# A change to a kernel

A Trainium2 kernel in raw Bass. Each change is traced through the code before it is run; then its result is given, and at the end why.

## The inputs

From the reference program:

~~~python
kernel_name = 'mk_hybrid_d1_jaxref_r8_848a8b'
~~~

The reference program's inputs, by name, type and shape:

~~~text
L0_attn_a_x: float32 [4, 512, 256]
L0_attn_a_Wq: float32 [256, 256]
L0_attn_a_bq: float32 [256]
L0_attn_a_Wk: float32 [64, 256]
L0_attn_a_bk: float32 [64]
L0_attn_a_Wv: float32 [64, 256]
L0_attn_a_bv: float32 [64]
L0_attn_a_Wo: float32 [256, 256]
L0_attn_a_bo: float32 [256]
L0_attn_b_Wq: float32 [256, 256]
L0_attn_b_Wk: float32 [256, 256]
L0_attn_b_Wv: float32 [256, 256]
L0_attn_b_Wo: float32 [256, 256]
L0_attn_b_lambda_q1: float32 [8]
L0_attn_b_lambda_k1: float32 [8]
L0_attn_b_lambda_q2: float32 [8]
L0_attn_b_lambda_k2: float32 [8]
L0_attn_b_subln_weight: float32 [16]
L0_ffn_Wg: float32 [16, 256]
L0_ffn_W1: float32 [16, 176, 256]
L0_ffn_W3: float32 [16, 176, 256]
L0_ffn_W2: float32 [16, 256, 176]
L0_ffn_Ws1: float32 [352, 256]
L0_ffn_Ws3: float32 [352, 256]
L0_ffn_Ws2: float32 [256, 352]
~~~

## The kernel

This version passes the check below. Parts that the changes do not touch are left out, as marked.

~~~python
from contextlib import ExitStack
import math
import numpy as np
import concourse.bass as bass
from concourse import mybir
F32 = mybir.dt.float32
BF16 = mybir.dt.bfloat16
I32 = mybir.dt.int32
ACT = mybir.ActivationFunctionType
ALU = mybir.AluOpType
X = mybir.AxisListType.X
ds = bass.ds
P = 128
B, T, E = 4, 512, 256
TB = T // P
NT = B * TB
CE = E // P
G = 8
# ... lines 19 to 34 left out
MASK = -3.0e38
# ... lines 36 to 38 left out
TOPK = 4
TH = NT // 2
SLOTS = 48
# ... lines 42 to 54 left out
def build(nc, ins, out):
    ctx = ExitStack()
    with ctx:
# ... lines 58 to 80 left out
        xg = arena[:, o_g:o_w].rearrange("p (q e) -> p q e", q=4)
        xgT = arena[:, o_w:o_w + 512].rearrange("p (a c t) -> p a c t", a=2, c=CE)
        hs = arena[:, o_w + 512:o_w + 1024].rearrange("p (a i) -> p a i", a=2)
        hsT = arena[:, o_w + 1024:o_w + 1536].rearrange("p (a c t) -> p a c t", a=2, c=2)
        yt = arena[:, o_w + 1536:o_w + 2560].rearrange("p (q e) -> p q e", q=4)
        gate = arena[:, o_w + 2560:o_w + 2560 + 2 * INTER].rearrange("p (a i) -> p a i", a=2)
        r16 = arena[:, o_w:o_w + 2048].rearrange("p (a t i j) -> p a t i j", a=2, t=TB, i=NE)
        arena2 = sb("arena2", [P, 2 * 16 * T // 2])
        qT = arena2[:, 0:16 * T // 2].bitcast(BF16).rearrange("p (r t) -> p r t", r=16)
        kT = arena2[:, 16 * T // 2:].bitcast(BF16).rearrange("p (r t) -> p r t", r=16)
        w2 = arena2[:, :].rearrange("p (c e d) -> p c e d", c=2, e=NE)
        scratch = sb("scratch", [P, 3 * 320 + G * TB * 34 + T])
        def part(start, width):
            return scratch[:, start:start + width]
        oT_sb = part(960, T)
        bm2 = sb("bm2", [P, 16, 4])
        nm = sb("nm", [P, 2, TB, 16])
        nr = sb("nr", [P, 2, TB, 16])
        ms = sb("ms", [P, TB, 2, 3, 8], BF16)
        mT = sb("mT", [48, T], BF16)
        rec = sb("rec", [P, 2, 16])
        otmp = sb("otmp", [P, 2, 16, 16])
        osq = sb("osq", [P, 2, TB, 32])
        ss = sb("ss", [P, NT, 16])
        lam = sb("lam", [P, 8])
        lamv = sb("lamv", [P, 4, D])
        coef = sb("coef", [P, 16])
        mv = sb("mv", [P, NT, 2])
        bst = sb("bst", [P, 2, 6])
        px_b = sb("px_b", [P, 3])
        rstd = sb("rstd", [P, NT])
        nw = sb("nw", [P, 4, NT])
        xn = sb("xn", [P, TB, E])
        xnT2 = sb("xnT2", [P, 2, CE, T])
        xnT = xnT2[:, 0]
        c_f = sb("c_f", [P, 128 + 16 + 256 + TH + SLOTS + TOPK])
        c_b = sb("c_b", [P, 128 + 256 + 256 + 256], BF16)
        wqkv = sb("wqkv", [P, CE, 768])
        wo = sb("wo", [P, CE, E])
        bv = sb("bv", [P, 64])
        bo = sb("bo", [P, E])
        gsub = sb("gsub", [P, 16])
        wg = sb("wg", [P, CE, NE])
        y_flat = y_sb[:, :, :].rearrange("p t e -> p (t e)")
        gathered = [arena[:, o_x:o_s].rearrange("p (n e) -> p n e", e=E), y_sb]
        sil = sb("sil", [P, 2, T])
        hw = sb("hw", [P, 2, T])
        sc = part(0, 2 * TH * NE).rearrange("p (a t e) -> p a t e", a=2, t=TH)
        sx = part(256, TH * NE).rearrange("p (t e) -> p t e", t=TH)
        rank = part(384, TH * NE).rearrange("p (t e) -> p t e", t=TH)
        slot = part(512, TH * NE).rearrange("p (t e) -> p t e", t=TH)
        before = part(640, (TH + 1) * NE).rearrange("p (t e) -> p t e", t=TH + 1)
        s1 = part(784, 3 * TH).rearrange("p (a t) -> p a t", a=3)
        gm = part(808, TH * 4).rearrange("p (t g) -> p t g", t=TH)
        g4 = part(840, 2 * TH * 16).rearrange("p (a t i j) -> p a t i j", a=2, t=TH, i=4)
        g1 = part(1096, 3 * TH * 4).rearrange("p (a t g) -> p a t g", a=3, t=TH)
        nt = part(1192, 4 * NE).rearrange("p (a e) -> p a e", a=4)
        slot_f = part(1256, TH * TOPK).rearrange("p (t k) -> p t k", t=TH)
        tile_f = part(1288, SLOTS)
        pick = part(1336, 2 * TH * TOPK * NE).rearrange("p (a t k e) -> p a t k e", a=2, t=TH, k=TOPK)
        taken = sb("taken", [P, TH, NE], BF16)
        slot_i = sb("slot_i", [P, NT, TOPK], I32)
        wk = sb("wk", [P, NT, TOPK])
        tile_e = sb("tile_e", [P, NJ], I32)
        zero = hw[:, 0, 0:E]
        x_slots = [nc.dram_tensor(f"x_slots{h}", (SLOTS * P, E), F32).ap() for h in range(2)]
        q_d = {s: nc.dram_tensor("q_" + s, (B, 2, 6, P, T), BF16).ap() for s in "ab"}
        k_d = {s: nc.dram_tensor("k_" + s, (B, BLOCKS[s] - 2, 3, P, T), BF16).ap() for s in "ab"}
        y_slots = [nc.dram_tensor(f"y_slots{h}", (SLOTS * P, E), F32).ap() for h in range(2)]
        pair_ps = ctx.enter_context(nc.psum_tensor("pair_ps", [P, RINGP, 2, 512], F32))
        st_ps = pair_ps[:, 0:2].rearrange("p r a c -> p r (a c)")
        s_ps = pair_ps[:, 2]
        o_ps = ctx.enter_context(nc.psum_tensor("o_ps", [P, 512], F32))
        t_ps = ctx.enter_context(nc.psum_tensor("t_ps", [P, 512], F32))
        t_bf = t_ps[:, :].bitcast(BF16)
        ident_f = c_f[:, 0:128]
        o = 128
        low4 = c_f[:, o:o + 16]
        low16 = c_f[:, o + 16:o + 272]
        steps = c_f[:, o + 272:o + 272 + TH]
# ... lines 161 to 168 stand in the diff
            return st_ps[:, t % 2, t // 2 % 2 * 512:t // 2 % 2 * 512 + E]
        def logits_ps(hf):
            return s_ps[:, hf, 256 * hf:256 * hf + TH * NE]
        S = {}
        def sm(name):
            if name not in S:
                S[name] = sem(name)
            return S[name]
        def hold(eng, name, value):
            eng.wait_ge(sm(name), value)
            eng.sem_inc(sm("passed"), 1)
        def fill_at(kind, n, u):
            return 10 * n + 2 * u + (1 if kind == "S" else 0)
        def pair_at(kind, n, u):
            return fill_at(kind, n, u) % RINGP
        def first_units(s, b, k):
            spread = (0, 2, 3, 5, 6, 8, 9, 10, 12)
            late = (0, 0, 0, 0, 0, 0, 2, 4, 6)
            phase = b - (2 if s == "a" else 1)
            if phase < 0:
                return range(0)
            if phase == 0:
                return range(late[k], late[k + 1])
            return range(12 * phase - 6 + spread[k], 12 * phase - 6 + spread[k + 1])
        def rest_units(s):
            return range(18 if s == "a" else 30, SPAIRS * LOOK)
        def ahead(s, n):
            return n if s == "b" else 0
        def kept(s, i, n):
            per = 48 if i % 2 == 0 else 16
            return per * (n + (B if s == "b" and i < 3 else 0))
        def past(f, n):
            return n if f == "h" else 0
        block = ctx.enter_context(nc.Block())
        x_d = ins["x"].rearrange("b (t p) e -> p (b t) e", p=P)
        out_d = out.rearrange("b (t p) e -> p (b t) e", p=P)
        def sp_attn_weights(sp, s):
            n = s + "_w"
            if s == "a":
                sp.dma_start(wo[:], ins["a_wo"].rearrange("(c p) n -> p c n", p=P)).then_inc(sm("a_wo"), 16)
                sp.dma_start(bo[:], ins["a_bo"].partition_broadcast(P)).then_inc(sm("a_wo"), 16)
            else:
                sp.dma_start(wqkv[:], ins["b_wqkv"].rearrange("(c p) n -> p c n", p=P)).then_inc(sm(n), 16)
                sp.dma_start(gsub[:], ins["b_g"].partition_broadcast(P)).then_inc(sm(n), 16)
                for j, l in enumerate(("lq1", "lk1", "lq2", "lk2")):
                    sp.dma_start(lamv[:, j, :], ins["b_" + l].partition_broadcast(P)).then_inc(sm(n), 16)
        def sp_move_maxima(sp, s, hp):
            sp.wait_ge(sm(s + "_m_evac"), hp + 1)
            h0 = 8 * (hp % 2)
            for par in range(2):
                r = 64 * par + KQ
                sp.dma_start(qT[r:r + 3, h0:h0 + 8, :], mT[24 * par:24 * par + 24, :]).then_inc(sm(s + "_m_rows"), 16)
        def sp_stacks(sp, s, m, name):
            b, g = m // G, m % G
            for par in range(2):
                lo, h0 = 64 * par, 8 * par + 2 * (g % 4)
                q = q_d[s][b, g // 4].rearrange("a (d h) t -> (a d) (h t)", h=16)
                sp.dma_start(qT[lo:lo + KQ, 2 * g:2 * g + 2, :].rearrange("p r t -> p (r t)"),
                             q[:, h0 * T:(h0 + 2) * T]).then_inc(sm(name), 16)
                if s == "b":
                    k, dst, w = k_d[s][b, g // 4], kT[lo:lo + KQ, 2 * g:2 * g + 2, :], 2
                else:
                    k, dst, w, h0 = k_d[s][b, 0], kT[lo:lo + KQ, g:g + 1, :], 1, 8 * par + g
                k = k.rearrange("a (d h) t -> (a d) (h t)", h=16)[:, h0 * T:(h0 + w) * T]
                dst = dst.rearrange("p r t -> p (r t)")
                for r, rows in ((0, 24), (24, 16), (40, 8)):
                    sp.dma_start(dst[r:r + rows], k[0:rows]).then_inc(sm(name), 16)
        def sp_store_parts(sp, s, b):
            n = BLOCKS[s]
            for i in range(n):
                sp.wait_ge(sm(s + "_lo"), n * b + i + 1)
                if i % 2 == 0:
                    q = q_d[s][b, i // 2].rearrange("a p t -> p a t")
                    for part, a, m in ((0, 0, 3), (1, 3, 2), (2, 5, 1)):
                        sp.dma_start(q[:, a:a + m], parts[:, i, part].unsqueeze(1).to_broadcast([P, m, T]))\
                            .then_inc(sm(f"kept{i}"), 16)
                else:
                    sp.dma_start(k_d[s][b, i // 2].rearrange("a p t -> p a t"), parts[:, i]).then_inc(sm(f"kept{i}"), 16)
        def sp_attn(sp, s):
            sp_store_parts(sp, s, 0)
# ... lines 249 to 266 left out
            for n in range(SLOT_N - G):
# ... lines 268 to 271 left out
                if s == "a":
                    h, i = n // 12, n % 12
                    sp.dma_start(x_slots[h][i * 4 * P:(i + 1) * 4 * P, :].rearrange("(a p) e -> p a e", p=P),
                                 zero.unsqueeze(1).to_broadcast([P, 4, E])).then_inc(sm("slots_clear"), 16)
# ... lines 276 to 312 left out
        def _(sp):
# ... lines 314 to 317 left out
            sp.dma_start(y_flat[:, 0:896], ins["c_b"]).then_inc(sm("to_cast"), 16)
# ... lines 319 to 348 left out
        def pool_m_split(pool, s, hp):
# ... lines 350 to 353 left out
            ch(pool.tensor_copy(ms[:, :, :, 0, :], m))
            ch(pool.tensor_tensor(rest, m, ms[:, :, :, 0, :], ALU.subtract))
            ch(pool.tensor_copy(ms[:, :, :, 1, :], rest))
            pool.tensor_tensor(ms[:, :, :, 2, :], rest, ms[:, :, :, 1, :], ALU.subtract).then_inc(sm(s + "_m_split"), 1)
        def pool_causal(pool, s, n, u):
# ... lines 359 to 362 left out
            elif u < 4:
# ... lines 364 to 437 left out
        def act_v(act, b, u):
            t = TB * b + u
            act.wait_ge(sm("b_v"), t + 1)
            ps = pair_ps[:, 0, u % 2, 0:256].rearrange("p (g h c) -> p g h c", g=G, h=2)
            act.activation(v_all[:, :, t, 0:16], ps[:, :, 0, :], ACT.Copy)
            act.activation(v_all[:, :, t, 17:33], ps[:, :, 1, :], ACT.Copy).then_inc(sm("b_v_done"), 1)
        def act_block(act, s, b, i):
            j = BLOCKS[s] * b + i
            act.wait_ge(sm(s + "_pj"), j + 1)
            ps = pair_ps[:, 0, i % 2]
            if s == "a":
                if b > 0:
                    act.wait_ge(sm("a_lo"), 3 * b - 2 + i)
                act.activation(px[:, i], ps, ACT.Identity, bias=px_b[:, i:i + 1]).then_inc(sm("a_px"), 1)
# ... lines 452 to 455 left out
            else:
                if b > 0:
                    act.wait_ge(sm(f"kept{i}"), kept(s, i, b))
                act.activation(parts[:, i, 0], ps, ACT.Copy).then_inc(sm("b_hi"), 1)
# ... lines 460 to 642 left out
        def dve_prologue(dve, s):
# ... lines 644 to 651 left out
            if s == "a":
                dve.wait_ge(sm("to_cast"), 16)
                dve.tensor_copy(c_b[:], y_flat[:, 0:896]).then_inc(sm("cast"), 1)
# ... lines 655 to 672 left out
        def dve_max(dve, s, m, u, at):
# ... lines 674 to 676 left out
            src = pair_ps[:, at]
# ... lines 678 to 680 left out
            elif u < 4:
# ... lines 682 to 701 left out
        def dve_norm(dve, s, n):
# ... lines 703 to 705 left out
            if s == "a":
                ch = Chain(dve, sm("norm_chain"), n)
                ch(dve.reciprocal(rec[:, 0, :], o3[:, :, D]))
                dve.tensor_tensor(y_sb[:, b * TB:(b + 1) * TB, 32 * g:32 * g + 32].rearrange("p t (h d) -> p t h d", d=D),
                                  o3[:, :, 0:D].rearrange("p (t h) d -> p t h d", t=TB),
                                  rec[:, 0, :].rearrange("p (t h) -> p t h", t=TB).unsqueeze(3).to_broadcast([P, TB, HG, D]),
                                  ALU.mult).then_inc(sm("a_norm_done"), 1)
            else:
# ... lines 714 to 716 left out
                dve.tensor_tensor(otmp[:, n % 2], o3[:, :, 0:16], rec[:, 1, :].unsqueeze(2).to_broadcast([P, 16, 16]),
# ... lines 718 to 741 left out
        def dve_out(dve, s):
# ... lines 743 to 749 left out
            def prepare(t):
                if s == "a":
                    ch(dve.tensor_tensor(x_sb[:, t, :], x_sb[:, t, :], bo[:], ALU.add))
                else:
                    y = y_sb[:, t, :].rearrange("p (h c) -> p h c", h=16)
                    ch(dve.tensor_tensor(y, y, ss[:, t, :].unsqueeze(2).to_broadcast([P, 16, 16]), ALU.mult))
                    dve.tensor_tensor(y, y, gsub[:].unsqueeze(1).to_broadcast([P, 16, 16]), ALU.mult)\
# ... lines 757 to 768 left out
        def dve_ffn(dve, f):
# ... lines 770 to 774 left out
            def scores(hf):
# ... lines 776 to 779 left out
                dve.tensor_tensor(sx[:], lg, s1[:, 0, :].unsqueeze(2).to_broadcast([P, TH, NE]), ALU.subtract)\
# ... lines 781 to 784 left out
                ch(dve.tensor_tensor(w, w, s1[:, 2, :].unsqueeze(2).to_broadcast([P, TH, NE]), ALU.mult))
                ch(dve.tensor_reduce(gm[:], w.rearrange("p t (g e) -> p t g e", g=4), X, ALU.max))
                gj = gm[:].unsqueeze(2).to_broadcast([P, TH, 4, 4])
                gi = gm[:].unsqueeze(3).to_broadcast([P, TH, 4, 4])
                l4 = low4.unsqueeze(1).to_broadcast([P, TH, 16])
# ... lines 790 to 798 left out
                ch(dve.tensor_tensor(sv, w.rearrange("p t (g e) -> p t g e", g=4),
                                     g1[:, 1].unsqueeze(3).to_broadcast([P, TH, 4, 4]), ALU.mult))
                ch(dve.tensor_tensor(sv, sv, g1[:, 2].unsqueeze(3).to_broadcast([P, TH, 4, 4]), ALU.add))
            def ranks(h):
                part = sx[:, TB * h:TB * h + TB, :]
                sj = part.unsqueeze(2).to_broadcast([P, TB, NE, NE])
                si = part.unsqueeze(3).to_broadcast([P, TB, NE, NE])
# ... lines 806 to 808 left out
                ch(dve.tensor_tensor(f1, f1, low16.unsqueeze(1).to_broadcast([P, TB, 256]), ALU.mult))
# ... lines 810 to 813 left out
            def slots(hf):
# ... lines 815 to 822 left out
                ch(dve.tensor_tensor(c8, before[:, TH, :].unsqueeze(2).to_broadcast([P, NE, TH]),
                                     steps.unsqueeze(1).to_broadcast([P, NE, TH]), ALU.is_gt))
                ch(dve.tensor_reduce(nt[:, 0, :], c8, X, ALU.add))
                c16 = flat[:, 0:NE * NE].rearrange("p (i j) -> p i j", i=NE)
                ch(dve.tensor_tensor(c16, low16.rearrange("p (i j) -> p i j", i=NE),
                                     nt[:, 0, :].unsqueeze(1).to_broadcast([P, NE, NE]), ALU.mult))
# ... lines 829 to 832 left out
                ch(dve.tensor_tensor(slot[:], slot[:], nt[:, 3, :].unsqueeze(1).to_broadcast([P, TH, NE]), ALU.add))
            def assign(hf):
                flat = r16.rearrange("p a t i j -> p (a t i j)")
                sh = [P, TH, TOPK, NE]
                ch(dve.tensor_tensor(pick[:, 0], rank[:].unsqueeze(2).to_broadcast(sh),
                                     ranks_i.unsqueeze(1).unsqueeze(3).to_broadcast(sh), ALU.is_equal))
                ch(dve.tensor_tensor(pick[:, 1], pick[:, 0], slot[:].unsqueeze(2).to_broadcast(sh), ALU.mult))
                ch(dve.tensor_reduce(slot_f[:], pick[:, 1], X, ALU.add))
                dve.tensor_copy(slot_i[:, hf * TH:hf * TH + TH, :], slot_f[:]).then_inc(sm("e_slots"), 1)
                ch(dve.tensor_tensor(pick[:, 0], pick[:, 0], sc[:, hf].unsqueeze(2).to_broadcast(sh), ALU.mult))
                ch(dve.tensor_reduce(wk[:, hf * TH:hf * TH + TH, :], pick[:, 0], X, ALU.add))
                c48 = flat[:, 0:SLOTS * NE].rearrange("p (j e) -> p j e", e=NE)
                ch(dve.tensor_tensor(c48, tiles_i.unsqueeze(2).to_broadcast([P, SLOTS, NE]),
                                     nt[:, 2, :].unsqueeze(1).to_broadcast([P, SLOTS, NE]), ALU.is_ge))
# ... lines 847 to 944 left out
        def pe_v(pe, s, b, u):
# ... lines 946 to 950 left out
            elif b > 0:
# ... lines 952 to 965 left out
        def pe_piece(pe, s, b, k):
            if k == 0:
                pe_turn(pe, s, b, 0)
                pe_turn(pe, s, b, 1)
            elif k <= 2:
                pe_v(pe, s, b, k - 1)
                pe_turn(pe, s, b, k + 1)
            elif k == 3:
                pe_v(pe, s, b, 2)
                pe_v(pe, s, b, 3)
            elif k - 4 < BLOCKS[s]:
                pe_block(pe, s, b, k - 4)
        def pe_first_scores(pe, s, i):
            m, u = i // SPAIRS, i % SPAIRS
            if u == 0:
                pe_stack_in(pe, s, m)
            if i >= 2:
                pe.wait_ge(sm(s + "_max_done"), i - 1)
            pe_scores(pe, s, m, u, 1 + i % 2)
            if i == 5 * SPAIRS - 1:
                pe.wait_ge(sm(s + "_xnT"), NT)
                pe_m_tr(pe, s, 0)
        def pe_stack_in(pe, s, m):
            pe.wait_ge(sm(f"in{m % 2}"), IN_DMAS * (m // 2 + 1 + ahead(s, SLOT_N // 2)))
        def pe_prologue(pe, s):
            for b in range(B):
                for k in range(8):
                    pe_piece(pe, s, b, k)
                    for i in first_units(s, b, k):
                        pe_first_scores(pe, s, i)
            for i in rest_units(s):
                pe_first_scores(pe, s, i)
        def q_of(g, h, n, a, b_):
            r = 64 * (h % 2)
            return qT[r:r + n, 2 * g + h // 2, a:b_]
        def k_of(s, g, h, n, a, b_):
            r = 64 * (h % 2)
            return kT[r:r + n, (2 * g + h // 2) if s == "b" else g, a:b_]
        def pe_unit(pe, s, n, u):
            g = n % G
            at = pair_at("T", n, u)
            at = pair_ps[:, at]
            for part in range(1 if u < 2 else 2):
                for bank in range(2):
                    ps = at[:, bank]
                    if u < 2:
                        h = 2 * u + bank
                        mm = pe.matmul(ps, k_of(s, g, h, KM, 0, P), q_of(g, h, KM, 0, T), start=True, stop=True,
                                       skip_group_check=True)
                    elif u < 4:
                        h = 2 * (u - 2) + bank
                        if part == 0:
                            mm = pe.matmul(ps[:, P:T], k_of(s, g, h, KM, P, 2 * P), q_of(g, h, KM, P, T), start=True,
                                           stop=False, skip_group_check=True)
                        else:
                            mm = pe.matmul(ps[:, 0:P], k_of(s, g, h, KM, 3 * P, 4 * P), q_of(g, h, KM, 3 * P, T),
                                           start=False, stop=True, skip_group_check=True)
                    else:
                        h = 2 * part + bank
                        mm = pe.matmul(ps[:, 256 * part:256 * part + 256], k_of(s, g, h, KM, 2 * P, 3 * P),
                                       q_of(g, h, KM, 2 * P, T), start=part == 0, stop=part == 1, skip_group_check=True)
            mm.then_inc(sm(s + "_st_done"), 1)
        def pe_scores(pe, s, m, u, at):
            g = m % G
            at = pair_ps[:, at]
            for part in range(1 if u < 2 else 2):
                for bank in range(2):
                    ps = at[:, bank]
                    if u < 2:
                        h = 2 * u + bank
                        pe.matmul(ps, q_of(g, h, KQ, 3 * P, T), k_of(s, g, h, KQ, 0, T), start=True, stop=False,
                                  skip_group_check=True)
                    elif u < 4:
                        h = 2 * (u - 2) + bank
                        if part == 0:
                            pe.matmul(ps[:, 0:3 * P], q_of(g, h, KQ, 2 * P, 3 * P), k_of(s, g, h, KQ, 0, 3 * P),
                                      start=True, stop=False, skip_group_check=True)
                        else:
                            pe.matmul(ps[:, 3 * P:T], q_of(g, h, KQ, 0, P), k_of(s, g, h, KQ, 0, P), start=False,
                                      stop=False, skip_group_check=True)
                    else:
# ... lines 1047 to 1063 stand in the diff
            for i in range(TB):
                mm = pe.transpose(t_bf[0:48, i * P:(i + 1) * P], ms[:, i].rearrange("p a c r -> p (a c r)"), ident_b)
            mm.then_inc(sm(s + "_m_tr"), 1)
        def pe_pv(pe, s, n, j, last=False):
            b, g = n // G, n % G
            vw = 9 if s == "a" else 17
            for h in range(HG):
                v0 = 0 if s == "a" else 17 * (h // 2)
                if j == 0:
                    U, a, c = 5 * n + h // 2, 512 * (h % 2), 512
                elif j == 1:
                    U, a, c = 5 * n + 2 + h // 2, 512 * (h % 2) + P, 384
                elif j == 3:
                    U, a, c = 5 * n + 2 + h // 2, 512 * (h % 2), P
                else:
                    U, a, c = 5 * n + 4, 512 * (h % 2) + 256 * (h // 2), 256
                mm = pe.matmul(o_ps[32 * h:32 * h + vw, T - c:T], v_all[:, g, TB * b + j, v0:v0 + vw],
                               p_ring[:, U % RING, a:a + c], start=j == 0, stop=last, tile_position=(0, 32 * h),
                               skip_group_check=True)
            return mm
        def pe_pair_free(pe, s, kind, n, u):
            i = fill_at(kind, n, u) - RINGP
            while i >= 10 * LAST_S and i % 2 == 1:
                i -= RINGP
            if i == -RINGP:
                pe.wait_ge(sm("a_px" if s == "a" else "b_rest"), B * BLOCKS[s])
            elif i < 0:
                pe.wait_ge(sm(s + "_max_done"), SPAIRS * LOOK + i + 1)
            elif i % 2 == 0:
                pe.wait_ge(sm(s + "_exp_done"), UNITS * (i // 10) + i % 10 // 2 + 1)
            else:
                pe.wait_ge(sm(s + "_max_done"), SPAIRS * (i // 10 + LOOK) + i % 10 // 2 + 1)
        def pe_o_turn(pe, s, n):
            pe.wait_ge(sm(s + "_ot_evac"), n + 1)
            if n > 0:
                pe.wait_ge(sm(s + "_norm_done"), n)
            for i in range(TB):
                mm = pe.transpose(t_ps[:, i * P:(i + 1) * P], oT_sb[:, i * P:(i + 1) * P], ident_f)
            mm.then_inc(sm(s + "_otr_done"), 1)
        def pe_first_pv(pe, s, n):
            if n == 0:
                pe.wait_ge(sm("o_init"), 1 + ahead(s, 1))
                pe.wait_ge(sm(s + "_ones"), 1)
                pe.wait_ge(sm(s + "_v_done"), NT)
            pe.wait_ge(sm(s + "_masked"), 5 * n + 2)
            pe_pv(pe, s, n, 0).then_inc(sm(s + "_p_free"), 2)
        def pe_late_pv(pe, s, n, u):
            if u == 0:
                pe.wait_ge(sm(s + "_masked"), 5 * n + 4)
                pe_pv(pe, s, n, 1)
                pe_pv(pe, s, n, 3).then_inc(sm(s + "_p_free"), 2)
            else:
                pe.wait_ge(sm(s + "_masked"), 5 * n + 5)
                pe_pv(pe, s, n, 2, last=True).then_inc(sm(s + "_p_free"), 1)
        def pe_slot(pe, s, n):
            m_now = n % 4 == 3 and n + 1 < SLOT_N
            if n % 4 == 0:
                pe.wait_ge(sm(s + "_m_rows"), M_DMAS * (n // 4 + 1))
            for u in range(UNITS):
                pe_pair_free(pe, s, "T", n, u)
                pe_unit(pe, s, n, u)
                if n < LAST_S:
                    if u == 0:
                        pe_stack_in(pe, s, n + LOOK)
                    pe_pair_free(pe, s, "S", n, u)
                    pe_scores(pe, s, n + LOOK, u, pair_at("S", n, u))
                if u == 0 and m_now:
                    pe.wait_ge(sm(s + "_norm_done"), n - 1)
                    pe_m_tr(pe, s, (n + 1) // 4)
                if u < 2 and n > 0:
                    pe_late_pv(pe, s, n - 1, u)
                if u == 2 and n > 0:
                    if m_now:
                        pe.wait_ge(sm(s + "_m_evac"), (n + 1) // 4 + 1)
                    pe_o_turn(pe, s, n - 1)
                if u == 3:
                    pe_first_pv(pe, s, n)
        def pe_attn(pe, s):
            pe_prologue(pe, s)
            for n in range(SLOT_N):
# ... lines 1144 to 1170 left out
        def pe_ffn(pe, f):
# ... lines 1172 to 1193 left out
            def counts(hf):
                pe.wait_ge(sm("e_taken"), hf + 1 + past(f, 2))
                a = taken[:].rearrange("p t e -> p (t e)")
                pe.matmul(s_ps[:, 1, 0:P], upper, a, start=True, stop=True, skip_group_check=True)
                pe.matmul(s_ps[:, 1, P:2 * P], ones, a, start=False, stop=True, skip_group_check=True)\
# ... lines 1199 to 1207 left out
            def shared_out(k):
# ... lines 1209 to 1212 left out
                for u in range(TB):
                    mm = pe.matmul((t_ps if u < 2 else o_ps)[:, (u % 2) * E:(u % 2) * E + E],
                                   hw[0:m, k % 2, u * P:(u + 1) * P], ws2[0:m, c, :],
                                   start=c == 0 and u % 2 == 0, stop=c == 2, skip_group_check=True)
# ... lines 1217 to 1222 left out
                    counts(1)
                shared_out(k)
                if k + 2 < 3 * B:
                    shared_in(k + 2)
            def turn_in(j, q):
                hold(pe, f"load{q % 4}", 4 * (j - q % 4) + 16 + past(f, 16 * NJ // 4))
                for c in range(CE):
                    mm = pe.transpose((t_ps if q % 2 == 0 else o_ps)[:, c * P:(c + 1) * P],
                                      xg[:, q % 4, c * P:(c + 1) * P], ident_f)
                mm.then_inc(sm("e_x_tr"), 1)
            def expert(j):
                return pe.value_load(tile_e[0:1, ds(j, 1)], min_val=0, max_val=NE - 1)
            def first_layer(j, q, e):
                pe.wait_ge(sm("e_x_ev"), j + 1 + past(f, NJ))
                for c in range(CE):
                    mm = pe.matmul(s_ps[:, q % 2, 0:2 * INTER], xgT[:, q % 2, c, :],
                                   w13[:, c, ds(e, 1), :].rearrange("p a i -> p (a i)"), start=c == 0, stop=c == CE - 1)
                mm.then_inc(sm("e_h1"), 1)
            def turn_inner(j, q):
                pe.wait_ge(sm("e_hs"), j + 1 + past(f, NJ))
                for c in range(2):
                    mm = pe.transpose(st_ps[:, q % 2, c * P:(c + 1) * P], hs[:, q % 2, c * P:(c + 1) * P], ident_f)
                mm.then_inc(sm("e_h_tr"), 1)
            def second_layer(j, q, e):
                pe.wait_ge(sm("e_hT_ev"), j + 1 + past(f, NJ))
                for c in range(2):
                    mm = pe.matmul(st_ps[:, q % 2, 512:512 + E], hsT[:, q % 2, c, :],
                                   w2[:, c, ds(e, 1), :].rearrange("p a d -> p (a d)"), start=c == 0, stop=c == 1)
                mm.then_inc(sm("e_y_mm"), 1)
            pe.wait_ge(sm(f + "_we"), 4 * 16)
            pe.wait_ge(sm("e_hs0"), 1 + past(f, 1))
            turn_in(0, 0)
            turn_in(1, 1)
            first_layer(0, 0, expert(0))
            with pe.Fori(0, NJ // 8 - 1) as i:
                e = [expert(8 * i), expert(8 * i + 1)]
                for q in range(8):
                    j = 8 * i + q
                    turn_in(j + 2, q + 2)
                    turn_inner(j, q)
                    first_layer(j + 1, q + 1, e[q + 1])
                    if q < 7:
                        e.append(expert(j + 2))
                    second_layer(j, q, e[q])
            e = [expert(NJ - 8), expert(NJ - 7)]
            for q in range(8):
                j = NJ - 8 + q
                if q < 6:
                    turn_in(j + 2, q + 2)
                turn_inner(j, q)
                if q < 7:
                    first_layer(j + 1, q + 1, e[q + 1])
                if q < 6:
                    e.append(expert(j + 2))
                second_layer(j, q, e[q])
        @block.tensor
        def _(pe):
            pe.wait_ge(sm("consts"), 16)
            pe.wait_ge(sm("a_w"), 64)
            pe.wait_ge(sm("cast"), 1)
            pe_attn(pe, "a")
            pe_out(pe, "a")
            pe_ffn(pe, "f")
            pe.wait_ge(sm("b_w"), 112)
            pe_attn(pe, "b")
            pe_out(pe, "b")
            pe_ffn(pe, "h")
def constants():
    pos = np.arange(T, dtype=np.float32) + np.float32(1)
    theta = (10000.0 ** (-2.0 * np.arange(D // 2) / D)).astype(np.float32)
    ang = (pos[:, None] * theta[None, :]).astype(np.float32)
    cos, sin = np.cos(ang).T, np.sin(ang).T
    rows = np.arange(P) // 16
    rot = np.concatenate([cos[rows % 4], np.where(rows[:, None] < 4, -sin[rows % 4], sin[rows % 4])], 1)
    i4, i16 = np.arange(4), np.arange(NE)
    c_f = np.concatenate([
        np.eye(P),
        np.tile((i4[None, :] < i4[:, None]).reshape(1, -1), (P, 1)),
        np.tile((i16[None, :] < i16[:, None]).reshape(1, -1), (P, 1)),
        np.tile(np.concatenate([np.arange(TH) * P, np.arange(SLOTS), np.arange(TOPK)])[None, :], (P, 1))], 1)\
# ... lines 1303 to 1310 stand in the diff
    return ((4 * (4 * blk + gg) + 2 * pr + par) * D + d).reshape(-1)
def shared_k_rows():
    d, par, g = np.meshgrid(np.arange(D), np.arange(2), np.arange(G), indexing="ij")
    return (g * D + d).reshape(-1)
def kernel(L0_attn_a_x, L0_attn_a_Wq, L0_attn_a_bq, L0_attn_a_Wk, L0_attn_a_bk, L0_attn_a_Wv, L0_attn_a_bv,
           L0_attn_a_Wo, L0_attn_a_bo, L0_attn_b_Wq, L0_attn_b_Wk, L0_attn_b_Wv, L0_attn_b_Wo, L0_attn_b_lambda_q1,
           L0_attn_b_lambda_k1, L0_attn_b_lambda_q2, L0_attn_b_lambda_k2, L0_attn_b_subln_weight, L0_ffn_Wg,
           L0_ffn_W1, L0_ffn_W3, L0_ffn_W2, L0_ffn_Ws1, L0_ffn_Ws3, L0_ffn_Ws2):
    import concourse.bacc as bacc
    from concourse.bass_utils import run_bass_kernel_spmd as run
    n = np.asarray
    arrays = {
        "x": n(L0_attn_a_x),
        "a_wqkv": np.concatenate([n(L0_attn_a_Wq)[stack_rows(0)].T, n(L0_attn_a_Wk)[shared_k_rows()].T,
                                  n(L0_attn_a_Wq)[stack_rows(1)].T, n(L0_attn_a_Wv).T], 1),
        "a_bqk": np.stack([n(L0_attn_a_bq)[stack_rows(0)], n(L0_attn_a_bk)[shared_k_rows()],
                           n(L0_attn_a_bq)[stack_rows(1)]], 1),
        "a_bv": n(L0_attn_a_bv),
        "a_wo": n(L0_attn_a_Wo).T, "a_bo": n(L0_attn_a_bo),
        "b_wqkv": np.concatenate([w[stack_rows(i)].T for i in range(2) for w in (n(L0_attn_b_Wq), n(L0_attn_b_Wk))]
                                 + [n(L0_attn_b_Wv).T], 1),
        "b_wo": n(L0_attn_b_Wo).T, "b_g": n(L0_attn_b_subln_weight),
        "b_lq1": n(L0_attn_b_lambda_q1), "b_lk1": n(L0_attn_b_lambda_k1),
        "b_lq2": n(L0_attn_b_lambda_q2), "b_lk2": n(L0_attn_b_lambda_k2),
        "wg": n(L0_ffn_Wg).T,
        "w13": np.concatenate([n(L0_ffn_W1).transpose(2, 0, 1), n(L0_ffn_W3).transpose(2, 0, 1)], 2),
        "w2": np.concatenate([n(L0_ffn_W2).transpose(0, 2, 1), np.zeros((NE, 2 * P - INTER, E), np.float32)], 1),
        "ws1": n(L0_ffn_Ws1).T, "ws3": n(L0_ffn_Ws3).T, "ws2": n(L0_ffn_Ws2).T,
    }
    arrays |= constants()
    arrays = {k: np.ascontiguousarray(v) for k, v in arrays.items()}
    nc = bacc.Bacc("TRN2", target_bir_lowering=False, num_devices=1)
    ins = {k: nc.dram_tensor("in_" + k, v.shape, mybir.dt.from_np(v.dtype), kind="ExternalInput").ap()
           for k, v in arrays.items()}
    out = nc.dram_tensor("out_0", (B, T, E), F32, kind="ExternalOutput").ap()
    build(nc, ins, out)
    r = run(nc, [{"in_" + k: v for k, v in arrays.items()}], core_ids=[0])
    return r.results[0]["out_0"]
~~~

## The check

Each version is built for the chip and then run in the instruction-level simulator with its race detector on. The run must end, and the outputs must be finite and agree with the reference within bounds. A version can fail by a data race, a semaphore race, a deadlock, NaN or inf, wrong values, a read of memory that it has not written, or a refusal by the build. The simulator fills memory that was never written with NaN and refuses most reads of bytes that still belong to an earlier tile.

## Change 1, to the kernel above

~~~diff
--- before.py
+++ after.py
@@ -161,8 +161,7 @@
         tiles_i = c_f[:, o + 272 + TH:o + 272 + TH + SLOTS]
         ranks_i = c_f[:, o + 272 + TH + SLOTS:o + 272 + TH + SLOTS + TOPK]
         ident_b = c_b[:, 0:128]
-        mask_s = c_b[:, 128:384]
-        mask_t = c_b[:, 384:640]
+        mask_h = c_b[:, 384:640]
         upper = c_b[:, 640:768]
         ones = c_b[:, 768:896]
         def out_ps(t):
@@ -1047,17 +1046,19 @@
                         h = 2 * part + bank
                         pe.matmul(ps[:, 256 * part:256 * part + 256], q_of(g, h, KQ, P, 2 * P),
                                   k_of(s, g, h, KQ, 0, 2 * P), start=part == 0, stop=False, skip_group_check=True)
-            for bank in range(2):
-                ps = at[:, bank]
-                if u < 2:
-                    mm = pe.matmul(ps[:, 3 * P:T], ident_b, mask_s[:, 0:P], start=False, stop=True,
-                                   skip_group_check=True)
-                elif u < 4:
-                    mm = pe.matmul(ps[:, 2 * P:T], ident_b, mask_s, start=False, stop=True, skip_group_check=True)
-                else:
-                    mm = pe.matmul(ps.rearrange("p (j c) -> p j c", j=2)[:, :, P:2 * P], ident_b,
-                                   mask_s.rearrange("p (j c) -> p j c", j=2), start=False, stop=True,
-                                   skip_group_check=True)
+            n = 1 if u < 2 else 2
+            for half in range(2):
+                for bank in range(2):
+                    lo, ps = 64 * bank, at[:, bank]
+                    if u < 2:
+                        blocks = ps[:, 3 * P:T].unsqueeze(1)
+                    elif u < 4:
+                        blocks = ps[:, 2 * P:T].rearrange("p (j c) -> p j c", j=2)
+                    else:
+                        blocks = ps.rearrange("p (j c) -> p j c", j=2)[:, :, P:2 * P]
+                    mm = pe.matmul(blocks[:, :, 64 * half:64 * half + 64], mask_h[lo:lo + 64, half * P:half * P + P],
+                                   ident_b[lo:lo + 64, lo:lo + 64].unsqueeze(1).to_broadcast([64, n, 64]), start=False,
+                                   stop=half == 1, skip_group_check=True)
             mm.then_inc(sm(s + "_s_done"), 1)
         def pe_m_tr(pe, s, hp):
             hold(pe, s + "_m_split", hp + 1)
@@ -1303,8 +1304,8 @@
         .astype(np.float32)
     r = np.arange(P)
     ms = np.where(r[None, :] > r[:, None], MASK, 0.0)
-    mt = np.where(r[:, None] > r[None, :], MASK, 0.0)
-    c_b = np.concatenate([np.eye(P), ms, ms, mt, mt, r[:, None] < r[None, :], np.ones((P, P))], 1).astype(np.float32)
+    mh = np.concatenate([np.where((64 * half + r % 64)[:, None] > r[None, :], MASK, 0.0) for half in range(2)], 1)
+    c_b = np.concatenate([np.eye(P), ms, ms, mh, r[:, None] < r[None, :], np.ones((P, P))], 1).astype(np.float32)
     return {"c_f": c_f, "c_b": c_b, "rot": rot.astype(np.float32)}
 def stack_rows(blk):
     d, par, gg, pr = np.meshgrid(np.arange(D), np.arange(2), np.arange(4), np.arange(PR), indexing="ij")
~~~

### Trace

**Step 1. The diff, hunk by hunk.**
- Names: `mask_s = c_b[:, 128:384]` and `mask_t = c_b[:, 384:640]` go; `mask_h = c_b[:, 384:640]` comes in.
- `pe_scores`: the closing mask matmuls go from two (K=128, one per bank) to four (K=64, two column halves × two banks). They touch both banks of `pair_ps[:, at]`, and `s + "_s_done"` stays on the last one.
- `constants`: `mt, mt` is replaced by `mh`. This touches DRAM `c_b`, staged through `y_flat[:, 0:896]` into the bf16 tile `c_b`.

**Step 2. Width of the constant.** The old row is 128 + 128 + 128 + 128 + 128 + 128 + 128 = 896. In the new row `mh` concatenates two [128, 128] arrays on axis 1, giving 256 columns. The sum is 128 + 256 + 256 + 128 + 128 = 896. Then `upper = c_b[:, 640:768]` and `ones = c_b[:, 768:896]` keep their places, and `mh` starts at 384, which is exactly `mask_h`. The DMA `sp.dma_start(y_flat[:, 0:896], ins["c_b"])` keeps its shape.

**Step 3. Who writes `mask_h` before the first read?** `dve.tensor_copy(c_b[:], y_flat[:, 0:896]).then_inc(sm("cast"), 1)` writes all 896 columns. The tensor stream begins with `pe.wait_ge(sm("cast"), 1)`, ahead of `pe_attn(pe, "a")`. Layer b reads the same tile, and no printed line writes `c_b` again. The read is ordered and initialised.

**Step 4. Do the removed names live on elsewhere?** In the printed lines `mask_s` occurs only in the replaced block, and `mask_t` in no other line. `pool_causal` and parts of `dve_max` are left out, so their contents cannot be quoted. Nothing printed depends on either name.

**Step 5. Values of the mask.** Before: out[m, k] += `ms[m, k]`, which is MASK where k > m. Now the stationary operand is `mask_h[lo:lo + 64, half * P:half * P + P]`, 64 × 128, and the moving one is `ident_b[lo:lo + 64, lo:lo + 64]`. The product is lhsT.T @ rhs, so out[m, j, c] = mh[lo + c, 128·half + m].
- half 0, bank 0, c=5, m=3: row 5, (0 + 5) > 3, MASK. Key 5 is after query 3, as wanted.
- half 0, bank 1, c=5, m=3: row 69, 69 % 64 = 5, the same answer.
- half 1, bank 1, c=63, m=127: row 127, 64 + 63 = 127 > 127 is false, 0. The diagonal stays visible.
- half 1, bank 0, c=0, m=63: 64 > 63, MASK.

Precedence in `64 * half + r % 64` is as needed. Each output has one nonzero identity factor, and the others multiply a finite -3.0e38 by 0, so no NaN arises. The bf16 range holds that value, and it is the same rounded constant as before.

**Step 6. Output columns for each u.**
- u = 0, 1: `ps[:, 3 * P:T].unsqueeze(1)` is [128, 1, 128]; the halves land on columns 384–447 and 448–511. The scores are queries 3P..T against keys 0..T, so the diagonal block is 384–511.
- u = 2, 3: blocks at 256 and 384; half 0 covers 256–319 and 384–447, half 1 covers 320–383 and 448–511. Queries 2P..3P with keys 0..3P have their diagonal at 256–383; queries 0..P stored at 3P:T have theirs at 384–511.
- u = 4: with j of stride 256, `P:2 * P` gives 128–255 and 384–511. Queries P..2P against keys 0..2P put the diagonal in the second 128 of each half.

All columns of the old mask regions are covered once.

**Step 7. Shapes and legality.** `n` is 1 for u < 2 and 2 otherwise, matching the block counts. The moving operand is [64, n, 64], the output [128, n, 64], at most 128 columns, within one bank. Both operands are bf16 in SBUF on the same partitions, starting at 0 or 64. The partition comes from dim 0 in every pattern, and the zero step is on a read. Assigning `n` shadows nothing, since `pe_scores` has the arguments `s, m, u, at` and uses no outer `n`.

**Step 8. Does the accumulation still add?** The first score matmul in each bank has `start=True`; everything after it has `start=False`. The mask columns were all written by scores before: 0–511 for u < 2, 0:3P and 3P:T for u = 2, 3, and two 256-column pieces for u = 4. So the written bits are set and the mask adds. Half 0 now has `stop=False`, as 0:3P already had for every u < 2 group. The Trainium skill's page "PSUM — Partial Sum Buffer" says the last flag has no observable effect on the bits; `skip_group_check=True` is also kept.

**Step 9. Could row tiles collide in a bank?** K=64 at partition 0 and at 64 are different row tiles, and the same page warns that two row tiles must not write one bank at once. `lo = 64 * bank` sends bank 0 to rows 0–63 and bank 1 to rows 64–127. In the scores, `r = 64 * (h % 2)` with h = 2u + bank, 2(u−2) + bank or 2·part + bank gives h % 2 = bank, so each bank is written from one row half throughout. Stack rows `64 * par + KQ` leave KQ below 64. Adjacent `pe_unit` calls use the same bank-to-row mapping. The full-height neighbours `pe_pv`, `pe_o_turn` and `pe_m_tr` write `o_ps` or `t_ps`, which are other banks. No pair is exposed.

**Step 10. Is the increment on the last matmul enough?** `mm` ends as half 1, bank 1, in row tile 64; bank 0's last mask runs in row tile 0 just before. Formerly a K=128 matmul closed the group, so this is a new reliance. "TensorE: Matmul & The Clock Gate" in the Trainium skill states that concurrent matmuls start and end in program order, so one increment on the last tile is sound. `pe_unit` likewise increments only on its row-64 matmul.

**Step 11. Counts and reuse.** One `_s_done` increment per call remains. `pe_pair_free`, and in the prologue `pe.wait_ge(sm(s + "_max_done"), i - 1)`, still come before the first write of the pair. No wait was removed, and no SBUF tile grew.

**Step 12. Forecast.** No fault follows from the printed lines. The riskiest access is bank 0's last mask write from row tile 0, covered only by bank 1's increment; program-order completion closes it, and `lo = 64 * bank` closes the bank collision. What remains is a possible use of the removed names in unseen lines. The version is expected to pass.

Verdict before the run: it passes the check (chance of passing: 90 in 100).

### Result

The version passed the check. It also gave the right result on a Trainium2 chip.

## Why change 1 passed

A near version failed with a data race:

~~~text
PsumBankConflict: PSUM bank conflict (core 0): PE WRITE(pair_ps) and the earlier PE WRITE(pair_ps) both use PSUM bank 2, partitions 0-31, and nothing orders them: the earlier instruction is PE instruction #67 and engine PE is only synchronized with PE instructions through #60. PSUM collision: two Tensor Engine matmuls from different row tiles (stationary operands at SBUF partitions 0 and 64, tiling mode 64x128) write the same PSUM bank quadrant (partitions 0-127 and 0-127) without ordering. The PE array runs different row tiles of one tiling mode concurrently; on trn2 this is NRT error 1004 (PSUM_COLLISION) at 4 or more fp32 columns per matmul and silently wrong sums at 1-2 columns.
[cut]
~~~

From that version to this one (the hunks that bear on the fault; one other is left out):

~~~diff
--- before.py
+++ after.py
@@ -1048,16 +1047,17 @@
                         pe.matmul(ps[:, 256 * part:256 * part + 256], q_of(g, h, KQ, P, 2 * P),
                                   k_of(s, g, h, KQ, 0, 2 * P), start=part == 0, stop=False, skip_group_check=True)
-            for rows, bank in ((0, 0), (1, 1), (1, 0), (0, 1)):
-                lo, ps = 64 * rows, at[:, bank]
-                if u < 2:
-                    blocks = ps[:, 3 * P:T].unsqueeze(1)
-                elif u < 4:
-                    blocks = ps[:, 2 * P:T].rearrange("p (j c) -> p j c", j=2)
-                else:
-                    blocks = ps.rearrange("p (j c) -> p j c", j=2)[:, :, P:2 * P]
-                n = 1 if u < 2 else 2
-                mm = pe.matmul(blocks[:, :, lo:lo + 64], mask_t[lo:lo + 64, 0:P],
-                               ident_b[lo:lo + 64, lo:lo + 64].unsqueeze(1).to_broadcast([64, n, 64]), start=False,
-                               stop=True, skip_group_check=True)
+            n = 1 if u < 2 else 2
+            for half in range(2):
+                for bank in range(2):
+                    lo, ps = 64 * bank, at[:, bank]
+                    if u < 2:
+                        blocks = ps[:, 3 * P:T].unsqueeze(1)
+                    elif u < 4:
+                        blocks = ps[:, 2 * P:T].rearrange("p (j c) -> p j c", j=2)
+                    else:
+                        blocks = ps.rearrange("p (j c) -> p j c", j=2)[:, :, P:2 * P]
+                    mm = pe.matmul(blocks[:, :, 64 * half:64 * half + 64], mask_h[lo:lo + 64, half * P:half * P + P],
+                                   ident_b[lo:lo + 64, lo:lo + 64].unsqueeze(1).to_broadcast([64, n, 64]), start=False,
+                                   stop=half == 1, skip_group_check=True)
             mm.then_inc(sm(s + "_s_done"), 1)
         def pe_m_tr(pe, s, hp):
@@ -1305,6 +1305,6 @@
     r = np.arange(P)
     ms = np.where(r[None, :] > r[:, None], MASK, 0.0)
-    mt = np.where(r[:, None] > r[None, :], MASK, 0.0)
-    c_b = np.concatenate([np.eye(P), ms, ms, mt, mt, r[:, None] < r[None, :], np.ones((P, P))], 1).astype(np.float32)
+    mh = np.concatenate([np.where((64 * half + r % 64)[:, None] > r[None, :], MASK, 0.0) for half in range(2)], 1)
+    c_b = np.concatenate([np.eye(P), ms, ms, mh, r[:, None] < r[None, :], np.ones((P, P))], 1).astype(np.float32)
     return {"c_f": c_f, "c_b": c_b, "rot": rot.astype(np.float32)}
 def stack_rows(blk):
~~~

The easiest break is two row tiles writing one PSUM bank. `lo, ps = 64 * bank, at[:, bank]` prevents it: bank 0 is masked from rows 0–63, bank 1 from rows 64–127. The preceding scores agree, since `r = 64 * (h % 2)` and `h % 2` equals `bank` in all three branches.

The near version looped `for rows, bank in ((0, 0), (1, 1), (1, 0), (0, 1))` with `lo = 64 * rows`. Its third and fourth matmuls wrote each bank from the other row half, with no completion wait after the bank's earlier writes. The message names stationary partitions 0 and 64, mode 64x128, bank 2. The message gives #67 as the earlier of the two writes. The likely pair is a row-0 write to bank 0 of pair 1, as #67, and the `(1, 0)` mask after it; pair 1 is the first pair that `1 + i % 2` picks.

In `mask_t`, the partition itself chose the key, so the second key half needed rows 64–127. `mh` uses `64 * half + r % 64` and stores each key half on both partition halves, so each bank gets both without changing row tile. Values and written columns match the old mask.

The deciding rule is in the message and in the PSUM page that step 9 cites: different row tiles may not write one bank quadrant concurrently. The chip run of this version also gave the right result.

The trace in hindsight. The forecast was right. Step 9 decided it, and its cause is the one the near run shows. Steps 5 and 6 carry the other half: the repeated rows of `mh` give the right key in either row half, and both halves cover the old columns once.

Step 9 did not list the prologue neighbours `pe_turn`, `pe_v` and `pe_block`. The printed `act_v` and `act_block` read `pair_ps[:, 0]`, while prologue scores use pairs 1 and 2; the writers' bodies are left out. Step 4 rested on left-out lines for uses of the removed names; the successful build and run settle that doubt. Step 10's single increment rests on the stated program-order completion of matmuls; the runs are consistent with it.

To carry over. When a full-height matmul is split into K=64 row tiles, list the stationary start partition of every write of that tiling mode to each PSUM bank, earlier accumulating matmuls included, and check that it stays the same per bank or that a wait or an explicit drain orders the writes. If the row half no longer selects the data, check that the constant holds each half on both partition ranges.
